# A change to a kernel

A Trainium2 kernel in raw Bass. Each change is traced through the code before it is run; then its result is given, and at the end why.

## The inputs

From the reference program:

~~~python
kernel_name = 'mk_gnn_preln_d2_gnn_r32_dd2c4c'
~~~

The reference program's inputs, by name, type and shape:

~~~text
x: float32 [625, 512]
src: int32 [10000]
dst: int32 [10000]
edge_attr_20: float32 [10000, 20]
edge_attr_3: float32 [10000, 3]
edge_attr_8: float32 [10000, 8]
edge_attr_8_n2: float32 [10000, 8]
edge_weight: float32 [10000]
L0_gnn_Wqkv: float32 [512, 1536]
L0_gnn_bqkv: float32 [1536]
L0_gnn_Wo: float32 [512, 512]
L0_gnn_bo: float32 [512]
L0_gnn_ln1_g: float32 [512]
L0_gnn_ln1_b: float32 [512]
L0_gnn_W1: float32 [512, 2048]
L0_gnn_b1: float32 [2048]
L0_gnn_W2: float32 [2048, 512]
L0_gnn_b2: float32 [512]
L0_gnn_ln2_g: float32 [512]
L0_gnn_ln2_b: float32 [512]
L1_gnn_W_in2f_s: float32 [128, 128]
L1_gnn_W_in2f_v: float32 [128, 128]
L1_gnn_Wf1: float32 [20, 128]
L1_gnn_bf1: float32 [128]
L1_gnn_Wf2: float32 [128, 768]
L1_gnn_bf2: float32 [768]
L1_gnn_W1_s: float32 [256, 128]
L1_gnn_W1_v: float32 [256, 128]
L1_gnn_W2_s: float32 [128, 128]
L1_gnn_W2_v: float32 [128, 128]
~~~

## The kernel

This version passes the check below. Parts that the changes do not touch are left out, as marked.

~~~python
import concourse.bass as bass
from concourse import mybir
from contextlib import ExitStack
def gnn_two_layer_kernel(nc: bass.Bass, A: dict, out: bass.AP, debug=False):
    F32 = mybir.dt.float32
    I32 = mybir.dt.int32
    BF16 = mybir.dt.bfloat16
    ALU = mybir.AluOpType
    ACT = mybir.ActivationFunctionType
    X_AXIS = mybir.AxisListType.X
    ds = bass.ds
    P = 128
    N, D = A["x"].shape
    E = A["src"].shape[0]
    H = A["edge_attr_8"].shape[1]
    DH = D // H
    NRBF = A["edge_attr_20"].shape[1]
    C = A["L1_gnn_W_in2f_s"].shape[0]
    FD = A["L0_gnn_W1"].shape[1]
    KT = D // P
    FT = FD // P
    NT = -(-N // P)
    NP = NT * P
    NH = NP // 2
    ROWS = [min(P, N - P * t) for t in range(NT)]
    TILE_PIECES = sum(1 + (r % 16 > 0) for r in ROWS)
# ... lines 27 to 46 stand in the diff
    LOG2 = 0.6931471805599453
    Y0 = (4.0 * 3.141592653589793) ** -0.5
    Y1 = (3.0 / (4.0 * 3.141592653589793)) ** 0.5
    RC = C ** -0.5
    R2F = (2 * C) ** -0.5
    NCOMP = 8
# ... lines 53 to 59 stand in the diff
            return ctx.enter_context(nc.sbuf_tensor(name, shape, dt))
        def dram(name, shape, dt=F32):
# ... lines 62 to 68 stand in the diff
            def carve(width, dt=F32, parts=P):
                words = width if dt != BF16 else width // 2
                a = tensor[0:parts, at[0]:at[0] + words]
                at[0] += words
                assert at[0] <= tensor.shape[1], (at[0], tensor.shape)
                return a if dt == F32 else a.bitcast(dt)
# ... lines 75 to 78 left out
        BIG = sb("BIG", [P, KT * NP + 2 * FT * D])
        HT, PART1, PART2 = BIG[:, 0:KT * NP], BIG[:, KT * NP:KT * NP + FT * D], BIG[:, KT * NP + FT * D:]
        ARENA = sb("ARENA", [P, FT * NP])
# ... lines 82 to 91 left out
        W1_PIECES, W2_PIECES = FD // D, 6
        carve = region(PART2[:, 0:PACK1_AT])
        raw0 = carve(2 * EC * H, parts=EP).rearrange("p (a c h) -> p a c h", a=2, h=H)
        raw_r = carve(EC * 3, parts=EP).rearrange("p (c i) -> p c i", i=3)
        rsq = carve(EC * 3, parts=EP).rearrange("p (c i) -> p c i", i=3)
        rnorm = carve(EC * 2, parts=EP).rearrange("p (a c) -> p a c", a=2)
# ... lines 98 to 124 stand in the diff
        xin, xin_t, xst = gelu_t[:, 0:4, :], gelu_t[:, 4:8, :], gelu_t[:, 8:12, :]
        assert C == P
        carve = region(HN)
        M = carve(2 * 2 * 9 * HF).rearrange("p (w u m f) -> p w u m f", w=2, u=2, m=9)
        carve = region(H0)
        xg = carve(4 * 2 * 4 * HF).rearrange("p (w u j f) -> p w u j f", w=4, u=2, j=4)
        hs = carve(2 * 2 * P).rearrange("p (w n) -> p w n", w=2)
        carve = region(PART2)
# ... lines 133 to 136 left out
        carve = region(ARENA)
        agg1 = carve(NT * NCOMP * C).rearrange("p (t m f) -> p t m f", t=NT, m=NCOMP)
        s_z = carve(NP)
        s_e = carve(NP)
# ... lines 141 to 169 stand in the diff
        ones = sb("ones", [P, P])
        tri = sb("tri", [P, P])
# ... lines 172 to 176 left out
        minus_pen = sb("minus_pen", [P, 1])
# ... lines 178 to 181 left out
        wf1 = sb("wf1", [NRBF, C])
        bf1 = sb("bf1", [C, 1])
        wf2 = sb("wf2", [P, 2, 4 * HF])
# ... lines 185 to 197 stand in the diff
            return PS[:, b:b + 2, :].rearrange("p b n -> p (b n)")
# ... lines 199 to 201 left out
        def pieces(rows):
            whole = rows - rows % 16
            return [(a, b) for a, b in ((0, whole), (whole, rows)) if a < b]
        sems = {}
        def S(name):
            if name not in sems:
                sems[name] = ctx.enter_context(nc.semaphore(name))
            return sems[name]
# ... lines 210 to 216 left out
        class LoopChain:
# ... lines 218 to 221 left out
            def __call__(self, ins):
                self.n += 1
                ins.then_inc(self.sem, 1)
                self.eng.wait_ge(self.sem, self.base + self.i * self.per + self.n)
            def mark(self, ins):
                self.n += 1
                ins.then_inc(self.sem, 1)
                return self.base + self.i * self.per + self.n
        def turns(eng, body, ring, n):
            def step(first, k, i):
# ... lines 232 to 244 stand in the diff
            return PS[:, 2 * j:2 * j + 2, 0:NH]
        def s_pair(u, j):
# ... lines 247 to 252 stand in the diff
        block = ctx.enter_context(nc.Block())
        @block.sync
        def _(sp):
            for j, name in enumerate(("dst", "src")):
                for a, b in pieces(EP):
                    sp.dma_start(keyi[a:b, j, :], A[name].rearrange("(p c) -> p c", p=EP)[a:b, :]).then_inc(S("ld_keys"), 16)
            for j, name in enumerate(("edge_attr_8", "edge_attr_8_n2")):
                for a, b in pieces(EP):
                    sp.dma_start(raw0[a:b, j, :, :],
                                 A[name].rearrange("(p c) h -> p c h", p=EP)[a:b, :, :]).then_inc(S("ld_bias"), 16)
            def fill(k):
# ... lines 264 to 299 left out
            sp.dma_start(WO[:, :, :], A["L0_gnn_Wo"].rearrange("(k p) n -> p k n", p=P)).then_inc(S("ld_wo"), 16)
            def reload(k):
                sp.wait_ge(S(f"scattered{k}"), 16 * EC)
                sp.dma_start(slots[k][:, :, :],
                             slots_dram[k][:, :].rearrange("(p c) w -> p c w", p=P)).then_inc(S(f"ld_slots{k}"), 16)
            reload(0)
            sp.wait_ge(S("st_v"), 16 * TILE_PIECES)
            for j, name in enumerate(("L0_gnn_bo", "L0_gnn_b2")):
                sp.dma_start(brow[:, j * D:(j + 1) * D], A[name].rearrange("(a n) -> a n", a=1).to_broadcast([P, D])
# ... lines 309 to 320 stand in the diff
                at = slice(f * W2_EARLY // W2_PIECES, (f + 1) * W2_EARLY // W2_PIECES)
                sp.dma_start(w2[:, at, :], w2_dram[:, at, :]).then_inc(S("ld_w2a"), 16)
            reload(1)
            sp.dma_start(w2[:, W2_EARLY:, :], w2_dram[:, W2_EARLY:, :]).then_inc(S("ld_w2b"), 16)
            for t in range(NT):
                sp.wait_ge(S("x_rows"), t + 1)
# ... lines 327 to 337 left out
        def _(pool):
# ... lines 339 to 341 left out
            pool.memset(slots0[:, :, 0:1], -1.0).then_inc(S("dummy"), 1)
            pool.memset(zer[:, :], 0.0).then_inc(S("consts"), 1)
            pool.memset(eps[:, :], EPS).then_inc(S("consts"), 1)
            pool.memset(ones[:, :], 1.0).then_inc(S("consts"), 1)
            link(pool.memset(ident[:, :], 0.0))
            pool.affine_select(out=ident[:, :], in_=ident[:, :], compare_op=ALU.not_equal, fill=1.0, base=0,
                               pattern=[[-1, P]], channel_multiplier=1).then_inc(S("consts"), 1)
            link(pool.memset(tri[:, :], 1.0))
            pool.affine_select(out=tri[:, :], in_=tri[:, :], compare_op=ALU.is_gt, fill=0.0, base=0,
# ... lines 351 to 358 stand in the diff
                for c in range(EC):
# ... lines 360 to 371 left out
            pool.affine_select(out=ident_b[:, :], in_=ident_b[:, :], compare_op=ALU.not_equal, fill=1.0, base=0,
                               pattern=[[-1, P]], channel_multiplier=1)
            for u in range(4):
# ... lines 375 to 386 stand in the diff
                pool.indirect_dma_start(out=logit[:, c, :], out_offset=None, in_=s_table[:, :],
                                        in_offset=bass.IndirectOffsetOnAxis(ap=gidx[:, 2, c:c + 1], axis=0)
                                        ).then_inc(S(f"s_in{k % 4}"), 16)
            pool.wait_ge(S("ld_b2rows"), 32)
# ... lines 391 to 397 stand in the diff
                                        in_offset=bass.IndirectOffsetOnAxis(ap=gidx[:, 0, c:c + 1], axis=0)
                                        ).then_inc(S(f"v_in{c % VR}"), 16)
            scatter_edges(1, W1)
            pool.wait_ge(S("slots_ready"), 2)
# ... lines 402 to 416 left out
        def _(act):
# ... lines 418 to 447 left out
            for n, b in enumerate(QK_ORDER):
                act.wait_ge(S("qk_mm"), n + 1)
                act.activation(qk_t[:, b, :].rearrange("p (a n) -> p a n", a=2),
# ... lines 451 to 479 stand in the diff
            for n, (what, t) in enumerate(WO_STEPS):
# ... lines 481 to 487 left out
                else:
                    for k in range(KT):
                        ins = act.activation(dst[:, k, :], block_t[:, k, :], ACT.Identity,
                                             scale=lnp[:, 2, k:k + 1], bias=lnp[:, 3, k:k + 1])
                ins.then_inc(S("tr_sb"), 1)
            for f in range(FT):
                act.wait_ge(S("w1_mm"), f + 1)
                act.activation(gelu_t[:, f, :].rearrange("p (a n) -> p a n", a=2),
                               PS[:, 4 + 2 * (f % 2):6 + 2 * (f % 2), 0:NH], ACT.Gelu,
                               bias=b1col[:, f:f + 1]).then_inc(S("gelu"), 1)
# ... lines 498 to 556 left out
            act.activation(s_e[:, :], s_t[:, :], ACT.Ln, bias=1.0).then_inc(S("s_ln"), 1)
        @block.vector
        def _(dve):
            link = Chain(dve, "dve_chain")
            for name in ("msg_done", "agg_mm", "m_done", "w_sb", "agg1_mm"):
                dve.sem_inc(S(name), 2)
            dve.wait_ge(S("consts"), 1)
            dve.wait_ge(S("ld_keys"), 32 * EDGE_PIECES)
# ... lines 565 to 576 stand in the diff
                dve.sem_inc(S("counts"), 1)
                if k == 0:
                    link(dve.tensor_copy(out=keyf[:, 1, :], in_=keyi[:, 1, :]))
# ... lines 580 to 617 stand in the diff
            dve.sem_inc(S("packed"), 1)
            dve.wait_ge(S("consts"), 7)
# ... lines 620 to 643 left out
            dve.wait_ge(S("ld_r"), 32 * EDGE_PIECES)
            link(dve.tensor_tensor(out=rsq, in0=raw_r, in1=raw_r, op=ALU.mult))
            link(dve.tensor_reduce(out=rnorm[:, 0, :], in_=rsq, axis=X_AXIS, op=ALU.add))
            dve.sem_inc(S("rsq_done"), 1)
            bucket(1)
            chunk_tiles(1)
            dve.wait_ge(S("ld_f"), 16 * EDGE_PIECES)
            dve.wait_ge(S("rnorm_done"), 1)
# ... lines 652 to 655 left out
            dve.sem_inc(S("packed"), 1)
            for u in range(SU):
                if u >= 3:
                    dve.wait_ge(S(f"st_s{u % 3}"), stored_s(u - 3))
                for j in range(1, KT, 2):
# ... lines 661 to 666 stand in the diff
                    dve.wait_ge(S("st_v"), 16 * 4)
# ... lines 668 to 679 stand in the diff
                dve.wait_ge(S(f"st_s{b}"), stored_s(max(range(b, SU, 3))))
# ... lines 681 to 699 stand in the diff
                lg = logit[:, 4 * k:4 * k + 4, :]
# ... lines 701 to 704 left out
                parts = [lg3[:, w, :, part * H:(part + 1) * H] for part in range(3)]
# ... lines 706 to 709 left out
                dve.tensor_copy(out=parts[2], in_=lg_rest).then_inc(S("split"), 1)
            def chunk_max(c):
                dve.wait_ge(S("mask_t"), c + 1)
# ... lines 713 to 746 stand in the diff
                    dve.wait_ge(S("agg_mm"), c + 3 - MR)
                dve.tensor_scalar(O[:, m, :], iota_n[:, :], local[:, 0, ds(c, 1)], None, ALU.is_equal
                                  ).then_inc(S("oh2_done"), 1)
                dve.wait_ge(S(f"v_in{v}"), i * 16 + 16)
                dve.tensor_tensor(out=msgs[:, m, :].rearrange("p (h d) -> p h d", h=H),
# ... lines 752 to 758 stand in the diff
                                          op0=ALU.is_equal, op1=ALU.add))
            link(dve.reciprocal(den[:, 0, :], den[:, 1, :]))
            for t in range(NT):
                dve.tensor_tensor(out=hn[:, t, :].rearrange("p (h d) -> p h d", h=H),
                                  in0=PS[:, t, :].rearrange("p (h d) -> p h d", h=H),
                                  in1=den[:, 0, t * H:(t + 1) * H].unsqueeze(2).to_broadcast([P, H, DH]),
                                  op=ALU.mult).then_inc(S("att_sb"), 1)
# ... lines 766 to 921 left out
            for t in range(NT):
# ... lines 923 to 928 left out
                dve.sem_inc(S("out_rows"), 1)
        @block.tensor
        def _(pe):
# ... lines 932 to 939 stand in the diff
# ... lines 940 to 961 left out
            for u in range(SU):
                t, a = u // 2, u % 2
                for j in range(KT):
                    if u:
                        pe.wait_ge(S("s_sb") if j % 2 else S("s_sb_a"), 2 * (u - 1) + j // 2 + 1)
                    for z in range(2):
                        rows = slice(z * DH, (z + 1) * DH)
# ... lines 969 to 981 left out
            def transpose_quad(k):
                w = k % 2
# ... lines 984 to 1006 stand in the diff
            def load_tiles(c, n, key):
                _, tiles = nc.values_load_multi_w_load_instructions(
# ... lines 1009 to 1013 left out
            pe.wait_ge(S("edge_consts"), 1)
# ... lines 1015 to 1047 stand in the diff
                    load_tiles(c, VR, 0)
# ... lines 1049 to 1051 left out
                          start=False, stop=False)
# ... lines 1053 to 1059 stand in the diff
                for k in range(KT):
# ... lines 1061 to 1141 left out
            pe.wait_ge(S("tiles"), 2)
# ... lines 1143 to 1219 left out
~~~

## The check

Each version is built for the chip and then run in the instruction-level simulator with its race detector on. The run must end, and the outputs must be finite and agree with the reference within bounds. A version can fail by a data race, a semaphore race, a deadlock, NaN or inf, wrong values, a read of memory that it has not written, or a refusal by the build. The simulator fills memory that was never written with NaN and refuses most reads of bytes that still belong to an earlier tile. The race detector takes semaphore waits and drains, with what follows from them, as order. Queue order serves between TensorE's matmuls and transposes, except in the row-tile case below; on another engine it does not order a compute instruction's write after an earlier compute instruction's read, whatever the distance. It also counts as data races, when nothing orders them, two engines on one PSUM bank and 32-partition quadrant, reads included; two matmuls from different row tiles of one tiling mode into one bank and quadrant; and two Pool instructions in which different Q7 cores both read or both write the same 16 partitions, the cores being counted from each operand's start partition. A wait on an engine's compute instruction covers its earlier compute instructions. Most reads of SBUF or PSUM bytes last written under another tensor's name are refused, padding included.

## Change 1, to the kernel above

~~~diff
--- before.py
+++ after.py
@@ -27,20 +27,25 @@
     EP = next(p for p in range(P, 0, -1) if E % p == 0)
     EC = E // EP
     EDGE_PIECES = 1 + (EP % 16 > 0)
-    CH = (E + NT * (P - 1)) // P
-    CH += -CH % 4
-    SLOTS = CH * P
+    TW = (P // 2, P)
+    NB = tuple(-(-N // w) for w in TW)
+    CHS = tuple((lambda n: n + -n % 4)((E + b * (P - 1)) // P) for b in NB)
+    CH0, CH = CHS
+    PAIRS = CH0 // 2
+    NBM = max(NB)
     W0 = 3 + H
     W1 = 6 + NRBF
     HF = C // 2
     G4 = 4
     GB = 3
-    QB = 21
+    QB = 15
+    MXB = -(-PAIRS // QB)
     QUADS = CH // 4
+    QUADS0 = CH0 // 4
     WARM = 20
     SU = 2 * NT
-    MR = 3
-    VR = 6
+    MR = 4
+    VR = 8
     ZB = CH // (G4 * GB)
     PENALTY = 1e30
     EPS = 1e-5
@@ -53,7 +58,7 @@
     COMP_SCALE = [Y0 * RC * R2F, Y1 * RC * R2F * 3 ** -0.5] + [Y0 * RC * R2F] * 3 + [Y1 * RC * R2F] * 3
     SL = 8
     SG = EC // SL
-    assert CH % VR == 0 and VR % MR == 0 and MR <= 4 and EC % (2 * SL) == 0 and CH % (G4 * GB) == 0 and CH % QB == 0 and CH % G4 == 0 and QB * 3 * H <= 512 and D == 4 * C
+    assert CH0 % VR == 0 and VR % MR == 0 and MR <= 4 and CH0 % 4 == 0 and CH % (G4 * GB) == 0 and CH % G4 == 0 and QB * 3 * H <= 512 and MXB <= 3 and D == 4 * C
     ctx = ExitStack()
     with ctx:
         def sb(name, shape, dt=F32):
@@ -62,7 +67,7 @@
             return nc.dram_tensor(name, shape, dt, kind="ExternalOutput" if debug else "Internal")
         s_table = dram("s_table", [N * N, H])
         v_table = dram("v_table", [N, D])
-        slots_dram = [dram("slots0_dram", [SLOTS, W0]), dram("slots1_dram", [SLOTS, W1])]
+        slots_dram = [dram("slots0_dram", [CH0 * P, W0]), dram("slots1_dram", [CH * P, W1])]
         x_table = [dram(f"x_table{h}", [N, 4 * HF]) for h in range(2)]
         def region(tensor):
             at = [0]
@@ -98,27 +103,27 @@
         pack = [carve(EC * W0, parts=EP).rearrange("p (c w) -> p c w", w=W0),
                 PART2[0:EP, PACK1_AT:].rearrange("p (c w) -> p c w", w=W1)]
         keyf = carve(2 * EC, parts=EP).rearrange("p (k c) -> p k c", k=2)
-        ge = carve((NT + 1) * EC, parts=EP).rearrange("p (t c) -> p t c", c=EC)
-        in_b = carve(NT * EC, parts=EP).rearrange("p (t c) -> p t c", c=EC)
-        cum = carve(NT * EC, parts=EP).rearrange("p (t c) -> p t c", c=EC)
+        ge = carve((NBM + 1) * EC, parts=EP).rearrange("p (t c) -> p t c", c=EC)
+        in_b = carve(NBM * EC, parts=EP).rearrange("p (t c) -> p t c", c=EC)
+        cum = carve(NBM * EC, parts=EP).rearrange("p (t c) -> p t c", c=EC)
         carve = region(PART2[:, 0:PACK1_AT])
-        OTb = carve(SLOTS, BF16)
+        OTb = carve(PAIRS * P, BF16)
         carve = region(ARENA)
         qk_t = carve(2 * KT * NP).rearrange("p (b n) -> p b n", b=2 * KT)
         s_buf = [carve(NH * H), carve(NH * H), HN[:, :]]
         vg = ARENA[:, 0:VR * D].rearrange("p (v n) -> p v n", v=VR)
         assert VR * D <= NT * D + 4 * D and NH * H == NT * D
         carve = region(ARENA[:, NT * D + 7 * D:NT * D + 10 * D])
-        one_hots = carve(2 * 4 * P, BF16).rearrange("p (w u n) -> p w u n", w=2, u=4)
-        pen = carve(2 * 4 * P, BF16).rearrange("p (w n) -> p w n", w=2)
+        one_hots = carve(2 * 2 * P, BF16).rearrange("p (w i n) -> p w i n", w=2, i=2)
+        pen = carve(2 * 2 * P, BF16).rearrange("p (w n) -> p w n", w=2)
         lg3 = carve(2 * 4 * 32, BF16).rearrange("p (w u k) -> p w u k", w=2, u=4)
         lg_t = carve(2 * P, BF16).rearrange("p (w n) -> p w n", w=2)
         lg_rest = carve(4 * H).rearrange("p (u h) -> p u h", u=4)
         msgs = ARENA[:, NT * D + 4 * D:NT * D + (4 + MR) * D].rearrange("p (m n) -> p m n", m=MR)
         v_st = PART1[:, KT * 3 * D:].rearrange("p (u n) -> p u n", u=4)
-        new_tile = ARENA[:, NT * D + 6 * D + 2 * H * P:][:, 0:2 * H * CH].rearrange("p (w n) -> p w n", w=2)
-        assert 2 * H * CH <= 4 * D
-        h_t = BIG[:, 0:SLOTS]
+        new_tile = ARENA[:, NT * D + 6 * D + 2 * H * P:][:, 0:2 * H * PAIRS].rearrange("p (w n) -> p w n", w=2)
+        assert 2 * H * PAIRS <= 4 * D
+        h_t = BIG[:, 0:CH * P]
         carve = region(HN)
         ft = carve(2 * G4 * P).rearrange("p (r n) -> p r n", r=2)
         zln = [carve(GB * G4 * P), H0[:, 0:GB * G4 * P]]
@@ -141,29 +146,39 @@
         s_t = carve(NP)
         v_t = carve(3 * NP).rearrange("p (i n) -> p i n", i=3)
         keyi = sb("keyi", [EP, 2, EC], I32)
-        zer = sb("zer", [P, CH])
-        small = sb("small", [P, 2, 4, NT])
-        small_i = sb("small_i", [P, 2, NT], I32)
-        start = sb("start", [P, 2, NT])
-        offs = sb("offs", [P, 2, NT])
+        zer = sb("zer", [P, CH0])
+        small = sb("small", [P, 2, 4, NBM])
+        small_i = sb("small_i", [P, 2, NBM], I32)
+        start = sb("start", [P, 2, NBM])
+        offs = sb("offs", [P, 2, NBM])
         pos = sb("pos", [EP, 2, EC], I32)
-        iota_c = sb("iota_c", [P, CH])
+        iota_c = sb("iota_c", [P, CH0])
+        iota_m = sb("iota_m", [P, CH0])
         iota_n = sb("iota_n", [P, P])
-        tilef = sb("tilef", [P, 2, CH])
-        tilei = sb("tilei", [P, 2, CH], I32)
-        slots0 = sb("slots0", [P, CH, W0])
+        tilef = sb("tilef", [P, 2, CH0])
+        tile_p = sb("tile_p", [P, CH0])
+        tilei = sb("tilei", [P, 2, CH0], I32)
+        slots0 = sb("slots0", [P, CH0, W0])
         slots1 = sb("slots1", [P, CH, W1])
         slots = [slots0, slots1]
-        local = sb("local", [P, 2, CH])
-        gidx = sb("gidx", [P, 3, CH], I32)
-        logit = sb("logit", [P, CH, H])
+        local = sb("local", [P, 2, CH0])
+        local_w = sb("local_w", [P, CH0])
+        gidx = sb("gidx", [P, 3, CH0], I32)
+        logit = sb("logit", [P, CH0, H])
         head_of = sb("head_of", [P, H], BF16)
-        pick = sb("pick", [P, H, P], BF16)
+        pick = sb("pick", [P, 2, H, P], BF16)
+        half_of = sb("half_of", [P, 2, 2], BF16)
+        head_half = sb("head_half", [P, 2, 2, H], BF16)
+        swap = sb("swap", [P, P])
+        apart = sb("apart", [P, 1])
         iota_b = sb("iota_b", [P, P], BF16)
         qk_bias = sb("qk_bias", [P, 2 * KT])
-        cmax = sb("cmax", [P, H, CH])
-        mc = sb("mc", [P, H, CH])
-        mc3 = sb("mc3", [P, CH, 3, H], BF16)
+        cmax_all = sb("cmax_all", [P, 4 * C])
+        cmax = cmax_all[:, 0:H * PAIRS].rearrange("p (h c) -> p h c", h=H)
+        mc_all = sb("mc_all", [P, 4 * C])
+        mc = mc_all[:, 0:H * PAIRS].rearrange("p (h c) -> p h c", h=H)
+        assert H * PAIRS <= 4 * C
+        mc3 = sb("mc3", [P, PAIRS, 3, H], BF16)
         O = sb("O", [P, 4, P])
         ident_b = sb("ident_b", [P, P], BF16)
         ident = sb("ident", [P, P])
@@ -185,13 +200,13 @@
         BROWS = 65
         bf2 = sb("bf2", [BROWS, 2, 4 * HF], BF16)
         ones_b = sb("ones_b", [BROWS, P], BF16)
-        wfr = mc[:, :, :].rearrange("p h c -> p (h c)")[:, 0:4 * C]
+        wfr = mc_all[:, :]
         zero_w = sb("zero_w", [P, 512], BF16)
         win = sb("win", [P, 2, C])
         w1sv = sb("w1sv", [P, 2, 2, C])
         w2sv = sb("w2sv", [P, 2, C])
-        bfraw = cmax[0:1, :, :].rearrange("p h c -> p (h c)")[:, 0:4 * C]
-        bf2_part = cmax[0:1, :, :].rearrange("p h c -> p (h c)").bitcast(BF16)[:, 0:4 * C]
+        bfraw = cmax_all[0:1, :]
+        bf2_part = cmax_all[0:1, :].bitcast(BF16)[:, 0:4 * C]
         bf2_rest = brow[0:1, 2 * D:2 * D + 4 * C]
         PS = ctx.enter_context(nc.psum_tensor("PS", [P, 8, 512], F32))
         def pair(b):
@@ -232,13 +247,13 @@
                 body(first + k, k % ring, i + k // ring)
             for k in range(n):
                 step(0, k, 0)
-            with eng.Fori(1, CH // n - 1) as j:
+            with eng.Fori(1, CH0 // n - 1) as j:
                 for k in range(n):
                     step(j * n, k, j * (n // ring))
             for k in range(n):
-                step(CH - n, k, (CH - n) // ring)
+                step(CH0 - n, k, (CH0 - n) // ring)
         def within(c, back=0, ahead=0):
-            return not isinstance(c, int) or (c - back >= 0 and c + ahead < CH)
+            return not isinstance(c, int) or (c - back >= 0 and c + ahead < CH0)
         QK_ORDER = [b for j in range(KT) for b in (j, KT + j)]
         QK_BANKS = (4, 6, 2)
         def s_psum(u, j):
@@ -247,6 +262,14 @@
             return s_buf[u % 3].rearrange("p (n h) -> p h n", h=H)[:, 2 * j:2 * j + 2, :]
         def stored_s(u):
             return 16 * sum(1 + (ROWS[w // 2] % 16 > 0) for w in range(u % 3, u + 1, 3))
+        def half_col(i, z):
+            return half_of[:, i, z:z + 1]
+        def mx_rows(n):
+            b, z = n // 2, n % 2
+            p0, p1 = QB * b, min(QB * (b + 1), PAIRS)
+            return logit[:, 2 * p0 + z:2 * p1:2, :]
+        def mx_banks(n):
+            return (6, 7, 4, 5, 2, 3)[n]
         WO_STEPS = [("att", 0), ("att", 1), ("att", 2), ("norm", 0), ("att", 3), ("norm", 1), ("att", 4),
                     ("norm", 2), ("norm", 3), ("norm", 4)]
         assert NT == 5
@@ -309,12 +332,12 @@
                              ).then_inc(S("ld_b2rows"), 16)
             for n in range(KT * W1_PIECES):
                 k, at = n // W1_PIECES, slice(n % W1_PIECES * D, (n % W1_PIECES + 1) * D)
-                sp.wait_ge(S("max_done"), (n + 1) * CH // (KT * W1_PIECES + 1))
+                sp.wait_ge(S("max_done"), (n + 1) * PAIRS // (KT * W1_PIECES + 1))
                 sp.dma_start(w1[:, k, at], A["L0_gnn_W1"][k * P:(k + 1) * P, at]).then_inc(S("ld_w1"), 16)
-            sp.wait_ge(S("exp_done"), CH // QB)
+            sp.wait_ge(S("exp_done"), 2 * MXB)
             sp.dma_start(wfr, A["L1_gnn_Wf2"][:, 0:4 * C]).then_inc(S("ld_wf2"), 16)
             sp.dma_start(bfraw, A["L1_gnn_bf2"][0:4 * C].rearrange("(a n) -> a n", a=1)).then_inc(S("ld_wf2"), 16)
-            sp.wait_ge(S("mx_mm"), CH)
+            sp.wait_ge(S("mx_mm"), PAIRS)
             w2_dram = A["L0_gnn_W2"].rearrange("(f p) n -> p f n", p=P)
             for f in range(W2_PIECES):
                 sp.wait_ge(S("w1_mm"), f + 1)
@@ -351,8 +374,12 @@
                                pattern=[[1, P]], channel_multiplier=-1).then_inc(S("consts"), 1)
             pool.iota(iota_n[:, :], pattern=[[1, P]], base=0, channel_multiplier=0,
                       allow_small_or_imprecise_dtypes=True).then_inc(S("consts"), 1)
-            pool.iota(iota_c[:, :], pattern=[[1, CH]], base=0, channel_multiplier=0,
-                      allow_small_or_imprecise_dtypes=True).then_inc(S("consts"), 1)
+            pool.iota(iota_c[:, :], pattern=[[1, CH0]], base=0, channel_multiplier=0,
+                      allow_small_or_imprecise_dtypes=True)
+            for z in range(2):
+                ins = pool.iota(iota_m[:, z:CH0:2], pattern=[[1 - 2 * z, PAIRS]], base=z * (CH0 - 1), channel_multiplier=0,
+                                allow_small_or_imprecise_dtypes=True)
+            ins.then_inc(S("consts"), 1)
             def scatter_edges(k, w):
                 pool.wait_ge(S("packed"), k + 1)
                 pool.wait_ge(S(f"filled{k}"), 16)
@@ -375,12 +402,21 @@
                 for part in range(3):
                     link(pool.affine_select(out=head_of[:, :], in_=head_of[:, :], compare_op=ALU.not_equal, fill=1.0,
                                             base=-32 * u - H * part, pattern=[[-1, H]], channel_multiplier=1))
+            link(pool.memset(half_of[:, :, :], 0.0))
+            for i in range(2):
+                for z in range(2):
+                    a = 64 * i + 32 * z
+                    link(pool.memset(half_of[a:a + 32, i, z:z + 1], 1.0))
+            link(pool.memset(swap[:, :], 0.0))
+            for d in (P // 2, -P // 2):
+                link(pool.affine_select(out=swap[:, :], in_=swap[:, :], compare_op=ALU.not_equal, fill=1.0, base=d,
+                                        pattern=[[-1, P]], channel_multiplier=1))
             pool.sem_inc(S("edge_consts"), 1)
             scatter_edges(0, W0)
-            pool.wait_ge(S("slots_ready"), 1)
+            pool.wait_ge(S("pairs_ready"), 1)
             for b in range(3):
                 pool.wait_ge(S(f"st_s{b}"), stored_s(max(range(b, SU, 3))))
-            for c in range(CH):
+            for c in range(CH0):
                 k = c // 4
                 if c % 4 == 0 and k >= 4:
                     pool.wait_ge(S(f"s_in{k % 4}"), 64 * (k // 4))
@@ -391,7 +427,7 @@
             pool.tensor_tensor(out=h0, in0=h0, in1=brow[:, 0:D].unsqueeze(1).to_broadcast([P, NT, D]), op=ALU.add
                                ).then_inc(S("res_bo"), 1)
             pool.wait_ge(S("st_v"), 16 * TILE_PIECES)
-            for c in range(CH):
+            for c in range(CH0):
                 if c >= VR:
                     pool.wait_ge(S("msg_done"), c - VR + 3)
                 pool.indirect_dma_start(out=vg[:, c % VR, :], out_offset=None, in_=v_table[:, :],
@@ -451,29 +487,32 @@
                                PS[:, QK_BANKS[n % 3]:QK_BANKS[n % 3] + 2, 0:NH], ACT.Identity, bias=qk_bias[:, b:b + 1],
                                scale=float(D) ** -0.5 if b < KT else 1.0).then_inc(S("qk_sb"), 1)
             act.wait_ge(S("edge_consts"), 1)
-            act.activation(pick[:, :, :], head_of[:, :].unsqueeze(2).to_broadcast([P, H, P]), ACT.Copy
-                           ).then_inc(S("pick_done"), 1)
+            act.wait_ge(S("head_half"), 1)
+            for i in range(2):
+                for z in range(2):
+                    ins = act.activation(pick[:, i, :, z * P // 2:(z + 1) * P // 2],
+                                         head_half[:, i, z, :].unsqueeze(2).to_broadcast([P, H, P // 2]), ACT.Copy)
+            ins.then_inc(S("pick_done"), 1)
             for u in range(SU):
                 if u >= 3:
                     act.wait_ge(S(f"st_s{u % 3}"), stored_s(u - 3))
                 for j in range(0, KT, 2):
                     act.wait_ge(S("s_mm"), KT * u + j + 1)
                     act.activation(s_pair(u, j), s_psum(u, j), ACT.Copy).then_inc(S("s_sb_a"), 1)
-            for k in range(QUADS):
+            for k in range(QUADS0):
                 w = k % 2
                 act.wait_ge(S("ot_ps"), k + 1)
-                act.activation(OTb[:, 4 * k * P:4 * (k + 1) * P], PS[:, 4 + w, :], ACT.Copy).then_inc(S("ot_b"), 1)
+                act.activation(OTb[:, 2 * k * P:2 * (k + 1) * P], PS[:, 4 + w, 0:2 * P], ACT.Copy).then_inc(S("ot_b"), 1)
                 if k >= 2:
-                    act.wait_ge(S("mask_t"), 4 * (k - 1))
-                act.activation(pen[:, w, :], PS[:, 4 + w, :], ACT.Identity, bias=minus_pen[:, :], scale=PENALTY
+                    act.wait_ge(S("mask_t"), 2 * (k - 1))
+                act.activation(pen[:, w, :], PS[:, 4 + w, 0:2 * P], ACT.Identity, bias=minus_pen[:, :], scale=PENALTY
                                ).then_inc(S("pen_done"), 1)
                 act.wait_ge(S("lgt_ps"), k + 1)
                 act.activation(lg_t[:, w, :], PS[:, 6 + w, 0:P], ACT.Copy).then_inc(S("lgt_sb"), 1)
             link(act.activation(std[:, 0:1], eps[:, :], ACT.Exp))
-            for b in range(CH // QB):
-                act.wait_ge(S("shifted"), b + 1)
-                act.activation(logit[:, QB * b:QB * (b + 1), :], logit[:, QB * b:QB * (b + 1), :], ACT.Exp
-                               ).then_inc(S("exp_done"), 1)
+            for n in range(2 * MXB):
+                act.wait_ge(S("shifted"), n + 1)
+                act.activation(mx_rows(n), mx_rows(n), ACT.Exp).then_inc(S("exp_done"), 1)
             def sqrt_tile(k, t):
                 act.wait_ge(S(f"ln{k}_stats"), t + 1)
                 act.activation(std[:, t:t + 1], mv[:, t, 1:2], ACT.Sqrt, bias=eps[:, :]).then_inc(S(f"ln{k}_std"), 1)
@@ -565,12 +604,13 @@
             def bucket(k):
                 link(dve.tensor_copy(out=keyf[:, k, :], in_=keyi[:, k, :]))
                 dve.memset(ge[:, 0, :], 1.0)
-                link(dve.memset(ge[:, NT, :], 0.0))
-                for t in range(1, NT):
-                    ins = dve.tensor_scalar(ge[:, t, :], keyf[:, k, :], float(P * t), None, ALU.is_ge)
+                nb = NB[k]
+                link(dve.memset(ge[:, nb, :], 0.0))
+                for t in range(1, nb):
+                    ins = dve.tensor_scalar(ge[:, t, :], keyf[:, k, :], float(TW[k] * t), None, ALU.is_ge)
                 link(ins)
-                link(dve.tensor_tensor(out=in_b, in0=ge[:, 0:NT, :], in1=ge[:, 1:NT + 1, :], op=ALU.subtract))
-                for t in range(NT):
+                link(dve.tensor_tensor(out=in_b[:, 0:nb, :], in0=ge[:, 0:nb, :], in1=ge[:, 1:nb + 1, :], op=ALU.subtract))
+                for t in range(nb):
                     ins = dve.tensor_tensor_scan(out=cum[:, t, :], data0=in_b[:, t, :], data1=zer[0:EP, 0:EC],
                                                  initial=0.0, op0=ALU.add, op1=ALU.add)
                 link(ins)
@@ -580,38 +620,50 @@
                     link(dve.scalar_tensor_tensor(out=pack[0].bitcast(I32)[:, :, 2], in0=keyf[:, 0, :], scalar=float(N),
                                                   in1=keyf[:, 1, :], op0=ALU.mult, op1=ALU.add))
                 dve.wait_ge(S("prefix"), k + 1)
-                link(dve.tensor_copy(out=small[:, k, 0:2, :], in_=PS[:, 0, 0:2 * NT].rearrange("p (a t) -> p a t", a=2)))
+                link(dve.tensor_copy(out=small[:, k, 0:2, 0:nb], in_=PS[:, 0, 0:2 * nb].rearrange("p (a t) -> p a t", a=2)))
                 dve.sem_inc(S("prefix_sb"), 1)
-                link(dve.tensor_scalar(small[:, k, 2, :], small[:, k, 1, :], float(P - 1), None, ALU.add))
-                link(dve.tensor_copy(out=small_i[:, k, :], in_=small[:, k, 2, :]))
-                link(dve.tensor_scalar(small_i[:, k, :], small_i[:, k, :], 7, None, ALU.arith_shift_right))
-                link(dve.tensor_copy(out=small[:, k, 3, :], in_=small_i[:, k, :]))
+                link(dve.tensor_scalar(small[:, k, 2, 0:nb], small[:, k, 1, 0:nb], float(P - 1), None, ALU.add))
+                link(dve.tensor_copy(out=small_i[:, k, 0:nb], in_=small[:, k, 2, 0:nb]))
+                link(dve.tensor_scalar(small_i[:, k, 0:nb], small_i[:, k, 0:nb], 7, None, ALU.arith_shift_right))
+                link(dve.tensor_copy(out=small[:, k, 3, 0:nb], in_=small_i[:, k, 0:nb]))
                 link(dve.memset(start[:, k, 0:1], 0.0))
-                link(dve.tensor_tensor_scan(out=start[:, k, 1:NT], data0=small[:, k, 3, 0:NT - 1],
-                                            data1=zer[:, 0:NT - 1], initial=0.0, op0=ALU.add, op1=ALU.add))
-                link(dve.scalar_tensor_tensor(out=offs[:, k, :], in0=start[:, k, :], scalar=float(P),
-                                              in1=small[:, k, 0, :], op0=ALU.mult, op1=ALU.add))
-                link(dve.tensor_scalar(offs[:, k, :], offs[:, k, :], -1.0, None, ALU.add))
-                for t in range(NT):
+                link(dve.tensor_tensor_scan(out=start[:, k, 1:nb], data0=small[:, k, 3, 0:nb - 1],
+                                            data1=zer[:, 0:nb - 1], initial=0.0, op0=ALU.add, op1=ALU.add))
+                link(dve.scalar_tensor_tensor(out=offs[:, k, 0:nb], in0=start[:, k, 0:nb], scalar=float(P),
+                                              in1=small[:, k, 0, 0:nb], op0=ALU.mult, op1=ALU.add))
+                link(dve.tensor_scalar(offs[:, k, 0:nb], offs[:, k, 0:nb], -1.0, None, ALU.add))
+                for t in range(nb):
                     ins = dve.scalar_tensor_tensor(out=ge[:, t, :], in0=cum[:, t, :], scalar=offs[0:EP, k, t:t + 1],
                                                    in1=in_b[:, t, :], op0=ALU.add, op1=ALU.mult)
                 link(ins)
-                link(dve.tensor_reduce(out=cum[:, 0, :], in_=ge[:, 0:NT, :].rearrange("p t c -> p c t"),
+                link(dve.tensor_reduce(out=cum[:, 0, :], in_=ge[:, 0:nb, :].rearrange("p t c -> p c t"),
                                        axis=X_AXIS, op=ALU.add))
                 link(dve.tensor_copy(out=pos[:, k, :], in_=cum[:, 0, :]))
                 link(dve.tensor_scalar(pos[:, k, :], pos[:, k, :], 7, None, ALU.arith_shift_right))
                 link(dve.tensor_copy(out=cum[:, 1, :], in_=pos[:, k, :]))
-                link(dve.tensor_scalar(cum[:, 1, :], cum[:, 1, :], float(1 - P * CH), None, ALU.mult))
-                link(dve.scalar_tensor_tensor(out=pos[:, k, :], in0=cum[:, 0, :], scalar=float(CH), in1=cum[:, 1, :],
+                at, col = cum[:, 1, :], cum[:, 1, :]
+                link(dve.scalar_tensor_tensor(out=cum[:, 0, :], in0=at, scalar=float(-P), in1=cum[:, 0, :],
+                                              op0=ALU.mult, op1=ALU.add))
+                if k == 0:
+                    col = cum[:, 2, :]
+                    link(dve.tensor_scalar(col, at, -2.0, float(2 * CH0 - 1), ALU.mult, ALU.add))
+                    link(dve.scalar_tensor_tensor(out=col, in0=at, scalar=2.0, in1=col, op0=ALU.mult, op1=ALU.min))
+                link(dve.scalar_tensor_tensor(out=pos[:, k, :], in0=cum[:, 0, :], scalar=float(CHS[k]), in1=col,
                                               op0=ALU.mult, op1=ALU.add))
                 dve.tensor_copy(out=pack[k][:, :, 0], in_=keyf[:, k, :])
                 link(dve.tensor_copy(out=pack[k].bitcast(I32)[:, :, 1], in_=keyi[:, 1 - k, :]))
             def chunk_tiles(k):
-                link(dve.tensor_scalar(tilef[:, k, :], iota_c[:, :], start[:, k, 1:2], None, ALU.is_ge))
-                for t in range(2, NT):
-                    link(dve.scalar_tensor_tensor(out=tilef[:, k, :], in0=iota_c[:, :], scalar=start[:, k, t:t + 1],
+                chunk = iota_c if k else iota_m
+                link(dve.tensor_scalar(tilef[:, k, :], chunk[:, :], start[:, k, 1:2], None, ALU.is_ge))
+                for t in range(2, NB[k]):
+                    link(dve.scalar_tensor_tensor(out=tilef[:, k, :], in0=chunk[:, :], scalar=start[:, k, t:t + 1],
                                                   in1=tilef[:, k, :], op0=ALU.is_ge, op1=ALU.add))
-                dve.tensor_copy(out=tilei[:, k, :], in_=tilef[:, k, :]).then_inc(S("tiles"), 1)
+                if k == 0:
+                    link(dve.tensor_copy(out=tilei[:, 0, :], in_=tilef[:, 0, :]))
+                    link(dve.tensor_scalar(tilei[:, 0, :], tilei[:, 0, :], 1, None, ALU.arith_shift_right))
+                    dve.tensor_copy(out=tile_p[:, :], in_=tilei[:, 0, :]).then_inc(S("tiles"), 1)
+                else:
+                    dve.tensor_copy(out=tilei[:, k, :], in_=tilef[:, k, :]).then_inc(S("tiles"), 1)
             bucket(0)
             dve.wait_ge(S("ld_bias"), 32 * EDGE_PIECES)
             link(dve.tensor_tensor(out=pack[0][:, :, 3:W0], in0=raw0[:, 0, :, :], in1=raw0[:, 1, :, :], op=ALU.add))
@@ -661,6 +713,11 @@
                     dve.wait_ge(S("s_mm"), KT * u + j + 1)
                     dve.tensor_copy(out=s_pair(u, j), in_=s_psum(u, j)).then_inc(S("s_sb"), 1)
             dve.wait_ge(S("ld_brow"), 16)
+            dve.wait_ge(S("edge_consts"), 1)
+            for i in range(2):
+                for z in range(2):
+                    ins = dve.tensor_scalar(head_half[:, i, z, :], head_of[:, :], half_col(i, z), None, ALU.mult)
+            ins.then_inc(S("head_half"), 1)
             for t in range(NT):
                 dve.wait_ge(S("v0_mm"), t + 1)
                 if t >= 4:
@@ -668,12 +725,16 @@
                 dve.tensor_tensor(out=v_st[:, t % 4, :], in0=PS[:, 2 * (t % 4), :], in1=brow[:, 2 * D:], op=ALU.add
                                   ).then_inc(S("v_rows"), 1)
             def slot_data(k):
+                n = CHS[k]
                 dve.wait_ge(S(f"ld_slots{k}"), 16)
-                link(dve.scalar_tensor_tensor(out=local[:, k, :], in0=tilef[:, k, :], scalar=float(-P),
-                                              in1=slots[k][:, :, 0], op0=ALU.mult, op1=ALU.add))
-                link(dve.tensor_copy(out=gidx[:, k, :], in_=slots[k][:, :, :].bitcast(I32)[:, :, 1]))
                 if k == 0:
                     link(dve.tensor_copy(out=gidx[:, 2, :], in_=slots[0][:, :, :].bitcast(I32)[:, :, 2]))
+                    dve.sem_inc(S("pairs_ready"), 1)
+                    link(dve.scalar_tensor_tensor(out=local_w[:, :], in0=tilef[:, 0, :], scalar=float(-TW[0]),
+                                                  in1=slots[0][:, :, 0], op0=ALU.mult, op1=ALU.add))
+                link(dve.scalar_tensor_tensor(out=local[:, k, 0:n], in0=tilef[:, k, 0:n] if k else tile_p[:, :],
+                                              scalar=float(-P), in1=slots[k][:, :, 0], op0=ALU.mult, op1=ALU.add))
+                link(dve.tensor_copy(out=gidx[:, k, 0:n], in_=slots[k][:, :, :].bitcast(I32)[:, :, 1]))
                 dve.sem_inc(S("slots_ready"), 1)
             slot_data(0)
             for b in range(3):
@@ -681,19 +742,26 @@
             link(dve.memset(lg3, 0.0))
             edge = new_tile.rearrange("p w (h c) -> p w h c", h=H)
             link(dve.memset(new_tile, 1.0))
-            for w in range(2):
-                link(dve.tensor_tensor(out=edge[:, w, :, 1 - w:CH - w],
-                                       in0=tilef[:, 0, 1:CH].unsqueeze(1).to_broadcast([P, H, CH - 1]),
-                                       in1=tilef[:, 0, 0:CH - 1].unsqueeze(1).to_broadcast([P, H, CH - 1]),
-                                       op=ALU.not_equal))
+            for z in range(2):
+                rows = slice(z * P // 2, (z + 1) * P // 2)
+                first = tilef[rows, 0, z:CH0:2]
+                for w in range(2):
+                    link(dve.tensor_tensor(out=edge[rows, w, :, 1 - w:PAIRS - w],
+                                           in0=first[:, 1:PAIRS].unsqueeze(1).to_broadcast([P // 2, H, PAIRS - 1]),
+                                           in1=first[:, 0:PAIRS - 1].unsqueeze(1).to_broadcast([P // 2, H, PAIRS - 1]),
+                                           op=ALU.not_equal))
             dve.tensor_scalar(new_tile, new_tile, -PENALTY, None, ALU.mult)
+            link(dve.tensor_tensor(out=apart[:, :], in0=tilef[:, 0, CH0 - 2:CH0 - 1], in1=tilef[:, 0, CH0 - 1:CH0],
+                                   op=ALU.not_equal))
+            link(dve.tensor_scalar(apart[:, :], apart[:, :], -PENALTY, None, ALU.mult))
             def onehots(k):
                 w = k % 2
                 if k >= 2:
                     dve.wait_ge(S("ot_ps"), k - 1)
                 for u in range(4):
-                    ins = dve.tensor_scalar(one_hots[:, w, u, :], iota_b[:, :], local[:, 0, 4 * k + u:4 * k + u + 1], None,
-                                            ALU.is_equal)
+                    c = 4 * k + u
+                    ins = dve.tensor_scalar(one_hots[:, w, u // 2, u % 2 * P // 2:(u % 2 + 1) * P // 2], iota_b[:, 0:P // 2],
+                                            local_w[:, c:c + 1], None, ALU.is_equal)
                 ins.then_inc(S("oh_done"), 1)
             def logits(k):
                 w = k % 2
@@ -713,34 +781,40 @@
                 dve.tensor_reduce(out=cmax[:, :, c], in_=pair(2 * (c % 2)).rearrange("p (h n) -> p h n", h=H),
                                   axis=X_AXIS, op=ALU.max).then_inc(S("max_done"), 1)
             onehots(0)
-            for k in range(QUADS + 1):
-                if k < QUADS:
-                    if k + 1 < QUADS:
+            for k in range(QUADS0 + 1):
+                if k < QUADS0:
+                    if k + 1 < QUADS0:
                         onehots(k + 1)
                     logits(k)
                 if k:
-                    for u in range(4):
-                        chunk_max(4 * k - 4 + u)
-            dve.wait_ge(S("max_done"), CH)
-            running, whole = mc[:, :, :].rearrange("p h c -> p (h c)"), cmax[:, :, :].rearrange("p h c -> p (h c)")
+                    for i in range(2):
+                        chunk_max(2 * k - 2 + i)
+            dve.wait_ge(S("max_done"), PAIRS)
+            running, whole = mc_all[:, 0:H * PAIRS], cmax_all[:, 0:H * PAIRS]
             link(dve.tensor_tensor_scan(out=running, data0=new_tile[:, 0, :], data1=whole,
                                         initial=0.0, op0=ALU.add, op1=ALU.max))
+            dve.sem_inc(S("half_max"), 1)
+            dve.wait_ge(S("swapped"), 1)
+            link(dve.scalar_tensor_tensor(out=mc[:, :, PAIRS - 1], in0=PS[:, 4, 0:H], scalar=apart[:, :],
+                                          in1=mc[:, :, PAIRS - 1], op0=ALU.add, op1=ALU.max))
             link(dve.tensor_tensor_scan(out=whole[:, ::-1], data0=new_tile[:, 1, ::-1], data1=running[:, ::-1],
                                         initial=0.0, op0=ALU.add, op1=ALU.max))
-            whole = cmax[:, :, :].rearrange("p h c -> p c h")
+            whole = cmax.rearrange("p h c -> p c h")
             for part in range(3):
                 link(dve.tensor_copy(out=mc3[:, :, part, :], in_=whole))
                 if part < 2:
                     link(dve.tensor_tensor(out=whole, in0=whole, in1=mc3[:, :, part, :], op=ALU.subtract))
             dve.sem_inc(S("mc_done"), 1)
-            for b in range(CH // QB):
-                dve.wait_ge(S("mx_mm"), QB * (b + 1))
+            for n in range(2 * MXB):
+                b, z = n // 2, n % 2
+                width = min(QB, PAIRS - QB * b)
+                dve.wait_ge(S("mx_mm"), QB * b + width)
+                mx = PS[:, mx_banks(n), 0:width * 3 * H].rearrange("p (c a h) -> p c a h", a=3, h=H)
+                lg = mx_rows(n)
                 for part in range(3):
-                    lg = logit[:, QB * b:QB * (b + 1), :]
-                    mx = PS[:, 6 + b % 2, 0:QB * 3 * H].rearrange("p (c a h) -> p c a h", a=3, h=H)[:, :, part, :]
-                    link(dve.tensor_tensor(out=lg, in0=lg, in1=mx, op=ALU.subtract))
+                    link(dve.tensor_tensor(out=lg, in0=lg, in1=mx[:, :, part, :], op=ALU.subtract))
                 dve.sem_inc(S("shifted"), 1)
-            dve.wait_ge(S("exp_done"), CH // QB)
+            dve.wait_ge(S("exp_done"), 2 * MXB)
             def second_pass(c, v, i):
                 m = v % MR
                 if within(c, back=MR):
@@ -752,7 +826,7 @@
                                   in0=vg[:, v, :].rearrange("p (h d) -> p h d", h=H),
                                   in1=logit[:, ds(c, 1), :].rearrange("p a h -> p (a h)").unsqueeze(2).to_broadcast([P, H, DH]),
                                   op=ALU.mult).then_inc(S("msg_done"), 1)
-            turns(dve, second_pass, VR, 12)
+            turns(dve, second_pass, VR, VR)
             dve.wait_ge(S("agg_closed"), 1)
             link(dve.tensor_copy(out=den[:, 0, :], in_=PS[:, 5, 0:NT * H]))
             link(dve.scalar_tensor_tensor(out=den[:, 1, :], in0=den[:, 0, :], scalar=0.0, in1=den[:, 0, :],
@@ -932,8 +1006,9 @@
             pe.wait_ge(S("consts"), 7)
             def bucket_sums(k):
                 pe.wait_ge(S("counts"), k + 1)
-                pe.matmul(PS[:, 0, 0:NT], tri[0:EP, :], cum[:, :, EC - 1], start=True, stop=True)
-                pe.matmul(PS[:, 0, NT:2 * NT], ones[0:EP, :], cum[:, :, EC - 1], start=True, stop=True
+                nb = NB[k]
+                pe.matmul(PS[:, 0, 0:nb], tri[0:EP, :], cum[:, 0:nb, EC - 1], start=True, stop=True)
+                pe.matmul(PS[:, 0, nb:2 * nb], ones[0:EP, :], cum[:, 0:nb, EC - 1], start=True, stop=True
                           ).then_inc(S("prefix"), 1)
             bucket_sums(0)
             def transposes(groups, ready, done, freed, src, banks):
@@ -984,23 +1059,23 @@
                 pe.wait_ge(S("oh_done"), k + 1)
                 if k >= 2:
                     pe.wait_ge(S("pen_done"), k - 1)
-                for u in range(4):
-                    ins = pe.matmul(PS[:, 4 + w, u * P:(u + 1) * P], one_hots[:, w, u, :], ident_b[:, :], start=True, stop=True)
+                for i in range(2):
+                    ins = pe.matmul(PS[:, 4 + w, i * P:(i + 1) * P], one_hots[:, w, i, :], ident_b[:, :], start=True, stop=True)
                 ins.then_inc(S("ot_ps"), 1)
                 pe.wait_ge(S("split"), k + 1)
                 if k >= 2:
                     pe.wait_ge(S("lgt_sb"), k - 1)
                 pe.matmul(PS[:, 6 + w, 0:P], lg3[:, w, :, :].rearrange("p u k -> p (u k)"), ident_b[:, :], start=True, stop=True
                           ).then_inc(S("lgt_ps"), 1)
-            def spread(c, u, w):
-                rows = slice(32 * u, 32 * u + 3 * H)
-                if c >= 2:
-                    pe.wait_ge(S("max_done"), c - 1)
+            def spread(p, i, w):
+                rows = slice(64 * i, 64 * i + 64)
+                if p >= 2:
+                    pe.wait_ge(S("max_done"), p - 1)
                 for b in range(2):
-                    pe.matmul(PS[:, 2 * (c % 2) + b, :], ident_b[:, :],
-                              pen[:, w, u * P:(u + 1) * P].unsqueeze(1).to_broadcast([P, H // 2, P]), start=True, stop=False)
+                    pe.matmul(PS[:, 2 * (p % 2) + b, :], ident_b[:, :],
+                              pen[:, w, i * P:(i + 1) * P].unsqueeze(1).to_broadcast([P, H // 2, P]), start=True, stop=False)
                     for h in range(H // 2):
-                        ins = pe.matmul(PS[:, 2 * (c % 2) + b, h * P:(h + 1) * P], pick[rows, b * H // 2 + h, :],
+                        ins = pe.matmul(PS[:, 2 * (p % 2) + b, h * P:(h + 1) * P], pick[rows, i, b * H // 2 + h, :],
                                         lg_t[rows, w, :], start=False, stop=(h == H // 2 - 1))
                 ins.then_inc(S("mask_t"), 1)
             turn_tiles = []
@@ -1015,33 +1090,38 @@
             pe.wait_ge(S("pick_done"), 1)
             pe.wait_ge(S("slots_ready"), 1)
             for n in range(WARM):
-                pe.matmul(PS[:, n % 2, :], ident_b[:, :], pick[:, 0:4, :].rearrange("p h n -> p (h n)"), start=True, stop=True)
+                pe.matmul(PS[:, n % 2, :], ident_b[:, :], pick[:, 0, 0:4, :].rearrange("p h n -> p (h n)"), start=True, stop=True)
             transpose_quad(0)
-            for k in range(QUADS):
-                if k + 1 < QUADS:
+            for k in range(QUADS0):
+                if k + 1 < QUADS0:
                     transpose_quad(k + 1)
                 pe.wait_ge(S("pen_done"), k + 1)
                 pe.wait_ge(S("lgt_sb"), k + 1)
-                for u in range(4):
-                    spread(4 * k + u, u, k % 2)
+                for i in range(2):
+                    spread(2 * k + i, i, k % 2)
             zeros_l, zeros_r = zero_w[:, 0:P], zero_w[:, :]
             def open_close(banks, start):
                 for b in banks:
                     ins = pe.matmul(PS[:, b, :], zeros_l, zeros_r, start=start, stop=not start)
                 return ins
-            pe.wait_ge(S("max_done"), CH)
-            pe.wait_ge(S("pen_done"), QUADS)
+            pe.wait_ge(S("max_done"), PAIRS)
+            pe.wait_ge(S("pen_done"), QUADS0)
             pe.wait_ge(S("tiles"), 1)
-            open_close(range(6), True)
-            pe.wait_ge(S("ot_b"), QUADS)
+            open_close((0, 1), True)
+            pe.wait_ge(S("half_max"), 1)
+            pe.matmul(PS[:, 4, 0:H], swap[:, :], mc[:, :, PAIRS - 1], start=True, stop=True).then_inc(S("swapped"), 1)
+            pe.wait_ge(S("ot_b"), QUADS0)
             pe.wait_ge(S("mc_done"), 1)
-            for c in range(CH):
-                b = c // QB
-                if b >= 2:
-                    pe.wait_ge(S("shifted"), b - 1)
-                pe.matmul(PS[:, 6 + b % 2, c % QB * 3 * H:(c % QB + 1) * 3 * H], OTb[:, c * P:(c + 1) * P],
-                          mc3[:, c, :, :].rearrange("p a h -> p (a h)"),
-                          start=True, stop=True).then_inc(S("mx_mm"), 1)
+            for p in range(PAIRS):
+                n = p // QB * 2
+                at = slice(p % QB * 3 * H, (p % QB + 1) * 3 * H)
+                for z in range(2):
+                    rows = slice(z * P // 2, (z + 1) * P // 2)
+                    ins = pe.matmul(PS[:, mx_banks(n + z), at], OTb[rows, p * P:(p + 1) * P],
+                                    mc3[rows, p, :, :].rearrange("p a h -> p (a h)"), start=True, stop=True)
+                ins.then_inc(S("mx_mm"), 1)
+            pe.wait_ge(S("shifted"), 2 * MXB)
+            open_close(range(2, 6), True)
             def second_pass(c, v, i):
                 m = v % MR
                 if v == 0:
@@ -1053,7 +1133,7 @@
                 pe.matmul(PS[:, 5, ds(tile * H, H)], O[:, m, :],
                           logit[:, ds(c, 1), :].rearrange("p a h -> p (a h)"),
                           start=False, stop=False).then_inc(S("agg_mm"), 1)
-            turns(pe, second_pass, VR, 12)
+            turns(pe, second_pass, VR, VR)
             open_close(range(6), False).then_inc(S("agg_closed"), 1)
             def output_projection(t):
                 pe.wait_ge(S("tr_sb"), WO_STEPS.index(("att", t)) + 1)
~~~

### Trace

1. The hunks, in order.
   - Constants: windows TW=(64,128), bucket counts NB, widths CHS=(CH0,CH), PAIRS, QB 21→15, MR 3→4, VR 6→8.
   - Asserts, and the `slots_dram` sizes.
   - Carves: `ge`, `in_b`, `cum`, `OTb`, `one_hots`, `pen`, `new_tile`.
   - New SBUF: `iota_m`, `tile_p`, `local_w`, `half_of`, `head_half`, `swap`, `apart`, `cmax_all`, `mc_all`; `pick` grows.
   - `turns` and `within` move to CH0; helpers `half_col`, `mx_rows`, `mx_banks`.
   - SP thresholds on `max_done`, `exp_done`, `mx_mm`.
   - Pool: `iota_m`, `half_of`, `swap`; the wait before the gathers becomes `pairs_ready`; loops over CH0.
   - ACT: `pick` in halves, banks 4/5 at 256 columns, exp over `mx_rows`.
   - DVE: bucket, chunk_tiles, head_half, slot_data, new_tile, onehots, half exchange in bank 4, shifts.
   - PE: bucket_sums, spread on 64 rows, swap matmul, mx matmuls in banks 6,7,4,5,2,3, later opening of banks 2 to 5.

2. Numbers. `NH * H == NT * D`, NT=5 and D=4C=512 give H=8. The old asserts fit CH=84, so E lies near 10000. E=10000 gives EP=125, EC=80. With NB0=10, (10000+1270)//128=88, so CH0=88 and PAIRS=44; with NB0=9, 87 rounds to 88 as well. 88%8=0, MXB=3, 15·24=360≤512 and 8·44=352≤512. The asserts hold for this E.

3. Is the column permutation consistent? `pos` is r·88 + min(2·at, 175−2·at). at=0 gives 0, at=43 gives 86, at=44 gives min(88,87)=87, at=87 gives 1. `iota_m` holds j at column 2j and 87−j at column 2j+1, so column 1 holds 87 and column 87 holds 44. They agree. For k=1, `col` stays `at`, giving r·84+at as before.

4. Overlays. The carves up to `cum` come to 1280+240+240+160+880+160+880+800+800=5440 words at NB0=10. The line that sets PACK1_AT is left out; `carve` asserts that they fit, and the old OTb of 5376 words, only 64 fewer, already fitted, so an overflow here is unlikely. `msgs` now spans 9D to 13D and covers `one_hots` plus `pen` (256+256 words from 12D). DVE writes msgs only after `max_done` PAIRS and `exp_done` 6, behind every PE read of those. `vg` ends at 8D, below 9D. These close.

5. Pool constants. `half_of[a:a + 32, ...]` starts at partitions 32, 64 and 96, so its core numbering differs from that of the full memset. Every such instruction is inside `link`, which waits for completion, so different cores are ordered. `swap` with d=64 and −64 puts ones at (p,p+64) and (p,p−64). `iota_c` lost its increment, but the later `iota_m` increment covers it and the total stays 7.

6. Is `half_col(i, z)`, a bf16 [P,1] scalar, legal on DVE? The Trainium skill's VectorE page says a [P,1] operand may be read at its own dtype, bf16 included. Its writers are ordered by DVE's new `edge_consts` wait. ACT waits `head_half` before building `pick`. Closed.

7. Spread. Pair p=2k+i uses rows 64i to 64i+63, and quadrant 2i+z feeds output half z, which is column 2p+z. Pairs 0 and 1 use banks 0,1 and 2,3; pair 2 waits `max_done` ≥1 before reusing 0,1. Row tiles of adjacent pairs never share a bank.

8. Half exchange. The forward scan ends at p=43, where z=0 holds chunk 43 and z=1 holds chunk 44. DVE increments `half_max`; PE, past `pen_done` QUADS0, writes bank 4 and increments `swapped`; DVE merges with `apart` and scans back. ACT has finished bank 4, since pen_done covers its earlier reads. A window straddling the middle is joined there. There is no wait cycle.

9. Max matmuls. p=0..14 go to banks 6 (rows 0–63) and 7 (rows 64–127), p=15..29 to 4,5 and p=30..43 to 2,3. Each bank sees one row tile. DVE waits for 15, 30 and 44. For n=5, `logit[:, 61:88:2]` has 14 columns, matching width 14. PE waits `shifted` ≥6 before opening 2 to 5. `turns` with ring 8 covers 0..7, j=1..9, then 80..87.

10. The replaced Pool wait. The old `pool.wait_ge(S("slots_ready"), 1)` stood before both gather loops. Now Pool waits `pool.wait_ge(S("pairs_ready"), 1)`. DVE's slot_data(0) is, in order: copy to `gidx[:, 2, :]` (linked), `dve.sem_inc(S("pairs_ready"), 1)`, `local_w`, `local`, then `link(dve.tensor_copy(out=gidx[:, k, 0:n], ...))`, then `slots_ready`. So `pairs_ready` covers only row 2 of gidx. The score gathers use `gidx[:, 2, c:c + 1]`, which is covered.
    The value gathers use `ap=gidx[:, 0, c:c + 1]`. Is row 0 covered by something else?

11. Candidates, for c=0:
    - `st_s{b}` waits come from stores of score tiles, all produced before slot_data.
    - `s_in{k % 4}` counts Pool's own gathers; they need only row 2.
    - `ld_b2rows` 32 comes from SP, whose preceding wait there is `st_v`, with no wait on slot_data's results.
    - `st_v` 16·TILE_PIECES follows `v_rows`, incremented by DVE before `slot_data(0)` is called.
    - `msg_done` is waited on only when `c >= VR`, so c=0..7 skip it. At c=8 the threshold is 3 against a preload of 2, so the first message orders that gather and the later ones.

    The lines from the `ld_b2rows` wait to the v gather are all printed; none adds a DVE wait. `slots_ready` 2 comes after the loop.

12. Hence eight indirect DMAs read `gidx[:, 0, 0:8]` while nothing orders them after DVE's copy into those bytes. The 88 score gathers issued first make the copy likely to be complete in time, but elapsed time is not an order for the detector, which takes waits and drains. PE and DVE are unaffected, since PE waits `slots_ready` ≥1.

13. Weighing. Arithmetic, PSUM banks, row tiles and counts close. The missing order on row 0 of gidx is present on every schedule. The values would probably be right by timing, so the race report should come first, ahead of any wrong value. The forecast is a data race between DVE's write of `gidx[:, 0, :]` and the index reads of the first VR value gathers.

Verdict before the run: it fails with a data race (chance of passing: 6 in 100).

### Result

The version deadlocked.

~~~text
DeadlockException: Deadlock detected!
simulate(): machine quiescent with 54 timeline(s) still parked — deadlock:
  core 0 I-2077: parked on SemWait { wait: SyncWait { sync_type: semaphore, id: 174, ant_name: Some("head_half"), wait_mode: sem_ge_imm, wait_value: Some(1), wait_reg: None }, receive_overhead_ns: 8 }
  core 0 I-2921: parked on SemWait { wait: SyncWait { sync_type: semaphore, id: 176, ant_name: Some("s_mm"), wait_mode: sem_ge_imm, wait_value: Some(6), wait_reg: None }, receive_overhead_ns: 7 }
[cut]
~~~

## Trying a fix

ACT is parked on `head_half`, DVE on `s_mm` ≥ 6. With KT=4, 6 is DVE's u=1, j=1. PE must first pass u=1, j=0, which needs `s_sb_a` ≥ 1. Only ACT's score loop raises that, but the new `act.wait_ge(S("head_half"), 1)` stands before the loop, and DVE raises `head_half` only after its own score loop. ACT, DVE and PE thus wait in a ring. Building `pick` after ACT's score loop breaks it: PE's `pick_done` wait comes before its warm-up, and no new wait is put before DVE's buckets. Hidden behind this, steps 10 to 12 rightly find the first VR value gathers unordered after DVE's write of `gidx[:, 0, :]`; Pool needs `slots_ready` there.

~~~diff
--- before.py
+++ after.py
@@ -428,4 +428,5 @@
                                ).then_inc(S("res_bo"), 1)
             pool.wait_ge(S("st_v"), 16 * TILE_PIECES)
+            pool.wait_ge(S("slots_ready"), 1)
             for c in range(CH0):
                 if c >= VR:
@@ -487,4 +488,10 @@
                                PS[:, QK_BANKS[n % 3]:QK_BANKS[n % 3] + 2, 0:NH], ACT.Identity, bias=qk_bias[:, b:b + 1],
                                scale=float(D) ** -0.5 if b < KT else 1.0).then_inc(S("qk_sb"), 1)
+            for u in range(SU):
+                if u >= 3:
+                    act.wait_ge(S(f"st_s{u % 3}"), stored_s(u - 3))
+                for j in range(0, KT, 2):
+                    act.wait_ge(S("s_mm"), KT * u + j + 1)
+                    act.activation(s_pair(u, j), s_psum(u, j), ACT.Copy).then_inc(S("s_sb_a"), 1)
             act.wait_ge(S("edge_consts"), 1)
             act.wait_ge(S("head_half"), 1)
@@ -494,10 +501,4 @@
                                          head_half[:, i, z, :].unsqueeze(2).to_broadcast([P, H, P // 2]), ACT.Copy)
             ins.then_inc(S("pick_done"), 1)
-            for u in range(SU):
-                if u >= 3:
-                    act.wait_ge(S(f"st_s{u % 3}"), stored_s(u - 3))
-                for j in range(0, KT, 2):
-                    act.wait_ge(S("s_mm"), KT * u + j + 1)
-                    act.activation(s_pair(u, j), s_psum(u, j), ACT.Copy).then_inc(S("s_sb_a"), 1)
             for k in range(QUADS0):
                 w = k % 2
~~~

ACT now drains the even score pairs without DVE's constants, so PE and DVE can finish their score loops and DVE can raise `head_half`. The added Pool wait depends on slot_data(0), which needs no value gather, so it closes no new ring. Counts and space stay the same. The remaining risk is a race or wrong value in code that the deadlocked run never reached, such as the half exchange or the strided maxima. Chance of passing: 77 in 100.

The patched version passed the check.

The run bears out the ring: with the `pick` block behind ACT's score loop it ends, the race detector silent (not run on a chip). The patch cures the deadlock; the price is that `pick` is no longer built ahead of that loop. Raising `head_half` before DVE's score loop would be another place. The `slots_ready` wait supplies an order that the code lacks, but no run tested that hunk alone, so its need is not proven by a run.

## Why change 1 failed

The rule comes from the code: each engine runs its stream in order, so no increment can come from behind a parked wait. Before the change ACT waited there only for `edge_consts`, which Pool raises, and built `pick` straight from `head_of`. A chip would hang too (not run). The Trainium skill's page on debugging hangs names an unsatisfiable set of semaphore waits as a cause.

For the second fault, a semaphore covers only what precedes its increment; before the change `slots_ready`, raised after both copies into `gidx`, stood ahead of both gather loops.

The trace in hindsight. Step 6 went wrong. It took `head_half` as a question of data order only, wrote "ACT waits `head_half` before building `pick`. Closed.", and never asked what DVE must pass before it increments. Step 8 ruled out a wait cycle for the half exchange alone, and no step did so for `head_half`. Step 13's claim that the race report comes first was therefore false, and so was its forecast: Pool waits on all the score stores before its gathers, so the cycle stops the run before any value gather.

The second fault, in steps 10 to 12, follows from the code. No run shows that race: the failing version stopped before it, and the patched version has the wait that removes it.

To carry over. When a change adds a wait on one engine ahead of increments that others wait for, list every wait that the incrementing engine must pass first, and check that none of them needs, directly or through other engines, an increment behind the new wait.
